# A change to a kernel

A Trainium2 kernel in raw Bass. Each change is traced through the code before it is run; then its result is given, and at the end why.

## The inputs

From the reference program:

~~~python
kernel_name = 'mk_decoder_preln_d2_seqx_r4_871ee4'
~~~

The reference program's inputs, by name, type and shape:

~~~text
x: float32 [8, 100, 256]
ctx_1024: float32 [8, 361, 256]
mask_BxS2_ik1: int32 [8, 361]
mask_BxS2_bk0: bool [8, 361]
L0_attn_Wq: float32 [256, 256]
L0_attn_bq: float32 [256]
L0_attn_Wk: float32 [256, 256]
L0_attn_bk: float32 [256]
L0_attn_Wv: float32 [256, 256]
L0_attn_bv: float32 [256]
L0_attn_Wo: float32 [256, 256]
L0_attn_bo: float32 [256]
L0_attn_pos_emb: float32 [1, 16, 250]
L0_xattn_Wq: float32 [256, 256]
L0_xattn_bq: float32 [256]
L0_xattn_Wk: float32 [256, 256]
L0_xattn_bk: float32 [256]
L0_xattn_Wv: float32 [256, 256]
L0_xattn_bv: float32 [256]
L0_ffn_Wr: float32 [256, 8]
L0_ffn_br: float32 [8]
L0_ffn_W1: float32 [8, 256, 256]
L0_ffn_b1: float32 [8, 256]
L0_ffn_W2: float32 [8, 256, 256]
L0_ffn_b2: float32 [8, 256]
L1_attn_W_aiv: float32 [256, 3072]
L1_attn_decay_bias: float32 [1024]
L1_attn_W_mix: float32 [1024, 256]
L1_attn_b_mix: float32 [256]
L1_xattn_Wq: float32 [256, 256]
L1_xattn_bq: float32 [256]
L1_xattn_Wk: float32 [256, 256]
L1_xattn_bk: float32 [256]
L1_xattn_Wv: float32 [256, 256]
L1_xattn_bv: float32 [256]
L1_xattn_Wo: float32 [256, 256]
L1_xattn_bo: float32 [256]
L1_ffn_weight: float32 [256, 256]
~~~

## The kernel

This version passes the check below. Parts that the changes do not touch are left out, as marked.

~~~python
from contextlib import ExitStack
import numpy as np
import concourse.bass as bass
from concourse import mybir
F32 = mybir.dt.float32
BF16 = mybir.dt.bfloat16
I32 = mybir.dt.int32
U32 = mybir.dt.uint32
U8 = mybir.dt.uint8
ALU = mybir.AluOpType
ACT = mybir.ActivationFunctionType
AX = mybir.AxisListType
B, T, D = 8, 100, 256
S = 361
H, DK = 16, 16
E = 8
N = B * T
CAP = N // E
P = 128
KT = D // P
HH = P // DK
G = 2
GB = B // G
GC = GB * T
EPS = 1e-5
MASKED = -1e30
REC = 1024
RT = REC // P
CHUNK = 64
TP = T + 1
FLOOR = 1e-10
NPOS = B + 1
SJ = [(0, 121), (121, 121), (242, 119)]
NJ = len(SJ)
PARTS = [(0, 0), (0, 1), (0, 2), (1, 0), (1, 1), (2, 0)]
ROW_MASK = len(PARTS) * DK
ROW_MAX = ROW_MASK + 1
KROWS = ROW_MAX + 3
HG = 4
VW = DK + 1
KSLOTS = 4
PSLOTS = 4
C_BQ0, C_BK0, C_BV0, C_BQX, C_BK1, C_BQ1, C_BV1, C_DEC, C_B1 = 0, 2, 4, 6, 8, 10, 12, 14, 22
NCB = C_B1 + 2 * E
R_BO0, R_BVX, R_BMIX, R_BO1 = range(4)
ROWBIAS = {0: R_BO0, 1: R_BVX, 3: R_BMIX, 4: R_BO1}
NBLOCKS = 6
def build(nc, a, out):
    ctx = ExitStack()
    with ctx:
        def sb(name, shape, dt=F32):
            return ctx.enter_context(nc.sbuf_tensor(name, shape, dt))
        def sem(name):
            return ctx.enter_context(nc.semaphore(name))
        def dram(name, shape, dt=F32):
            return nc.dram_tensor(name, shape, dt, kind="Internal").ap()
        PP = [ctx.enter_context(nc.psum_tensor(f"banks{i}", [P, 2, 512], F32)) for i in range(4)]
        PS = [PP[i // 2][:, i % 2] for i in range(8)]
        X = sb("X", [T, B, D])
        XN = sb("XN", [T, B, D])
        XT = sb("XT", [P, KT, N])
# ... lines 62 to 68 left out
        PICK = sb("PICK", [P, HG * VW])
# ... lines 70 to 73 left out
        CB = sb("CB", [P, NCB])
        RB = sb("RB", [T, 4, D])
        BR = sb("BR", [T, E])
# ... lines 77 to 79 left out
        DD = sb("DD", [P, B])
        CF = sb("CF", [P, NPOS])
        MW = 24 + HH + 24
        M = sb("M", [P, MW])
        PEM = sb("PEM", [P, NPOS, MW])
        SELT = sb("SELT", [P, B * KT, P])
        W0 = sb("W0", [P, 4, KT, D])
        WMIX = W0[:].rearrange("p a k d -> p (a k) d")
        WX = sb("WX", [P, 3, KT, D])
        WQK = sb("WQK", [P, KT, D])
        W4 = sb("W4", [P, 4, KT, D])
        WR = sb("WR", [P, KT, E])
        WF = sb("WF", [P, KT, D])
        WN = sb("WN", [P, KT, D])
# ... lines 94 to 101 left out
        CT = sb("CT", [P, KT, B * S])
        small = sb("small", [T, 14 * B * E])
        RA = sb("RA", [P, 8200])
        RBG = sb("RBG", [P, 2 * 3 * REC])
        RC = sb("RC", [P, 6500])
        RV = sb("RV", [P, B * NJ * H * VW])
        def part(region, at, *dims, dt=F32):
            n = int(np.prod(dims))
            words = n if dt != BF16 else (n + 1) // 2
            v = region[:, at:at + words]
            if dt != F32:
                v = v.bitcast(dt)
            names = "abcd"[:len(dims)]
            if len(dims) > 1:
                v = v.rearrange("p (" + " ".join(names) + ") -> p " + " ".join(names),
                                **dict(zip(names, dims)))
            return v
        R0 = part(RA, 0, 28 * T)
        O0 = part(RA, 2800, KT, N)
        K32 = [part(RA, 4400 + 3000 * i, KT, S) for i in range(2)]
        KP = [part(RA, 5124 + 1083 * i, 3, KT, S, dt=BF16) for i in range(2)]
        PB = [part(RC, 800 * i, B, T) for i in range(5)]
        GA = part(RC, 4000, B, T)
        AC = part(RC, 4800, B, T)
        AL = part(RC, 5600, B, T)
        MX = part(RC, 6400, T)
        RS = part(RA, 7290, T)
        QKV = [part(RV, 1600 * i, KT, N) for i in range(3)]
        CN = part(RBG, 0, NJ, B, D)
        QK = part(RC, 0, KT, N)
        PX = [part(RC, 1600 + 364 * i, S) for i in range(2)]
        PT1 = [part(RC, 2400 + 300 * i, NJ, T) for i in range(2)]
        PC = part(RC, 3000, KT, N)
        W1 = part(RA, 0, E, KT, D)
        W2 = part(RA, 4096, E, KT, D)
        HT = [part(RC, 200 * i, KT, CAP) for i in range(2)]
        EO = part(RC, 400, E, D)
        B2 = part(RC, 2448, E, D)
        WA = part(RBG, 0, KT, 3 * REC)
        DEC = part(RA, 0, RT, B, TP)
        UU = part(RC, 0, RT, B, TP)
        CTF = CT[:].rearrange("p k s -> p (k s)")
        SQ = [part(CTF, 808 * i, B, TP) for i in range(4)]
        CD = part(CTF, 808 * 4, B, TP)
        BT = [part(CTF, 808 * (5 + i), B, TP) for i in range(2)]
        V4 = part(RV, 0, B * NJ, H, VW)
        KS = [part(r, H * S // 2 * i, H, S, dt=BF16) for r in (RA, RBG) for i in range(2)]
        QS = part(RC, 0, H, N, dt=BF16)
        P4 = [part(CTF, 1600 * i, H * T) for i in range(3)] + [
            part(SELT[:].rearrange("p a b -> p (a b)"), 0, H * T)]
        QW = part(CTF, 4800, KT, GC)
        QP = part(WX[:].rearrange("p a k d -> p (a k d)"), 0, 3, KT, GC, dt=BF16)
        NM = sb("NM", [T, 2, H])
        NP = sb("NP", [T, 2, 3, H], BF16)
        NT = [sb(f"NT{i}", [3 * H, T], BF16) for i in range(2)]
        ONT = PS[7][:, 0:KT * T].rearrange("p (k t) -> p k t", k=KT)
        Y4 = PS[7][:, KT * T:KT * T + D]
        NPT = PS[7][0:3 * H, 460:460 + T // 2].bitcast(BF16)
        OS = part(WQK[:].rearrange("p k d -> p (k d)"), 0, HG * T)
        RC4 = sb("RC4", [T, H])
        ON = zrow[:].rearrange("p (h d) -> p h d", h=H)
        OT = [part(PEM[:].rearrange("p n x -> p (n x)"), KT * T * i, KT, T) for i in range(2)]
        def tiny(i, n=B * E):
            return small[:, i * B * E:i * B * E + n]
        def tbe(i):
            return tiny(i).rearrange("p (b e) -> p b e", b=B)
        def tb(i):
            return tiny(i, B)
# ... lines 170 to 176 left out
        ld_x = [sem(f"ld_x{g}") for g in range(G)]
        ld = {n: sem("ld_" + n) for n in ("cb", "w0", "pe", "ct", "cn", "wx", "w4", "rows", "masks",
                                          "wr", "wf", "w1", "w2", "b2", "wa", "wmix")}
        zero_st = sem("zero_st")
        ones_st = sem("ones_st")
        mask_st = sem("mask_st")
        k_st = [sem(f"k_st{i}") for i in range(2)]
        scat = sem("scat")
        xs_ld = [sem(f"xs_ld{g}") for g in range(G)]
        eo_st = sem("eo_st")
        gat = [sem(f"gat{b}") for b in range(B)]
        q_st = [[sem(f"q_st{g}{i}") for i in range(3)] for g in range(G)]
        qs_ld = [sem(f"qs_ld{g}") for g in range(G)]
# ... lines 190 to 192 left out
        nm_ld = [[sem(f"nm_{q}{i}") for i in range(2)] for q in ("sp", "pool")]
# ... lines 194 to 206 left out
        y_mm = sem("y_mm")
        x_new = sem("x_new")
        side_mm = sem("side_mm")
        side_out = sem("side_out")
# ... lines 211 to 283 left out
            def __init__(self, eng, semaphore):
                self.eng, self.sem, self.n = eng, semaphore, 0
            def __call__(self, ins):
                self.n += 1
                ins.then_inc(self.sem, 1)
                self.eng.wait_ge(self.sem, self.n)
        SIDE = ([("qk", 0)] + [("k", b) for b in range(3)] + [("f", 0)] + [("k", b) for b in range(3, B)]
                + [("v", b) for b in range(B)])
        SIDE_AT = {"cope": 3, "cope2": 4, "ln1": 6, "b1_0": 7, "b1_1": 8, "b1_3": 9, "b1_5": 10,
                   "b1_7": 11, "ln2": 12, "router": 13, "route": 16, "gather": 18}
        def side_items(point, done):
            n = SIDE_AT.get(point, 0)
            items = list(range(done[0], n))
            done[0] = max(done[0], n)
            return items
        UNITS = [(s, k) for odd in range(2) for k in range(KT) for s in range(odd, B, 2)]
        POOL_UNITS = [u for u in range(len(UNITS)) if u % 4 == 3]
        DVE_UNITS = [u for u in range(len(UNITS)) if u % 4 != 3]
        PSLOT = {u: i % 3 for i, u in enumerate(DVE_UNITS)} | {u: 3 + i % 2 for i, u in enumerate(POOL_UNITS)}
        SUM_POOL = [u for u in range(2 * B) if u % 3 == 1]
        SUM_DVE = [u for u in range(2 * B) if u % 3 != 1]
        SSLOT = {u: i % 3 for i, u in enumerate(SUM_DVE)} | {u: 3 + i % 2 for i, u in enumerate(SUM_POOL)}
        PAIRS = H // 2
        UNITS4 = HG * NJ
        TICKS = 2 * PAIRS
        PLAN = ([("maxima", 2 * i, i) for i in range(PAIRS)]
# ... lines 310 to 314 left out
        PLAN_END = TICKS * (B - 1) + 60
        ORDER = ("parts", "sums_tr", "normalise", "out_tr", "out_mm", "maxima", "scores", "weighted",
                 "os_evac", "add")
        def run_block4(**own):
            for tick in range(PLAN_END):
                for name in ORDER:
                    for n, at, x in PLAN:
                        b = (tick - at) // TICKS
                        if n == name and name in own and (tick - at) % TICKS == 0 and 0 <= b < B:
                            own[name](b, x)
        def load_queries(queue, g, i):
            queue.wait_ge(q_st[g][i], 16)
            for r, (_, qp) in enumerate(PARTS):
                if qp == i:
                    queue.dma_start(QS[DK * r:DK * r + DK, :, GC * g:GC * g + GC],
                                    q_parts[qp, :, GC * g:GC * g + GC].rearrange("(h d) s -> d h s", d=DK)
                                    ).then_inc(qs_ld[g], 16)
        def load_maxima(queue, b, i):
            queue.dma_start(QS[ROW_MAX + i:ROW_MAX + i + 1, :, b * T:b * T + T],
                            NT[b % 2][H * i:H * i + H]).then_inc(nm_ld[i == 2][b % 2], 16)
        def aiv_pair(i):
            return (i + 2) % 4
        def y_before(L):
            return B * (L - (1 if L > 2 else 0))
        def sum_keys(dve, v, u, used, done_sem):
            dve.wait_ge(used, u + 1)
            v.tensor_reduce(O0[:, u % KT, (u // KT) * T:(u // KT) * T + T],
                            PB[SSLOT[u]].rearrange("p s t -> p t s"), AX.X, ALU.add).then_inc(done_sem, 1)
        block = ctx.enter_context(nc.Block())
        @block.sync
        def _(sp):
# ... lines 346 to 349 left out
            def weights(dst, names, s):
                for i, n in enumerate(names):
                    sp.dma_start(dst[:, i], a[n].rearrange("(k p) n -> p k n", p=P)).then_inc(s, 16)
# ... lines 353 to 370 left out
            sp.dma_start(slots_in.rearrange("(e c) d -> c e d", c=CAP),
                         zrow[:].unsqueeze(1).broadcast_to([T, E, D])).then_inc(zero_st, 16)
            sp.dma_start(zeros_d, zrow[:, 0:D // 4]).then_inc(zero_st, 16)
            sp.dma_start(ones_d, onesb[:]).then_inc(ones_st, 16)
            sp.wait_ge(masks_ready, 2)
            sp.dma_start(mask_d, mk4[:]).then_inc(mask_st, 16)
            for b in range(B):
                sp.wait_ge(k_split, b + 1)
                for i in range(3):
                    sp.dma_start(k_parts[i, :, b, :].rearrange("(k p) s -> p k s", p=P),
                                 KP[b % 2][:, i]).then_inc(k_st[b % 2], 16)
            for i in range(2):
                sp.wait_ge(k_st[i], 16 * 3 * GB)
            sp.wait_ge(x_new, B)
            sp.dma_start(W1, a["L0_ffn_W1"].rearrange("e (k p) n -> p e k n", p=P)).then_inc(ld["w1"], 16)
            sp.dma_start(W2, a["L0_ffn_W2"].rearrange("e (k p) n -> p e k n", p=P)).then_inc(ld["w2"], 16)
            sp.dma_start(WMIX, a["L1_attn_W_mix"].rearrange("(k p) n -> p k n", p=P)).then_inc(ld["wmix"], 16)
            sp.wait_ge(x_new, 2 * B)
            sp.dma_start(B2, a["L0_ffn_b2"].unsqueeze(0).broadcast_to([P, E, D])).then_inc(ld["b2"], 16)
            sp.dma_start(WA, a["L1_attn_W_aiv"].rearrange("(k p) n -> p k n", p=P)).then_inc(ld["wa"], 16)
            sp.wait_ge(scat, 16 * B)
            for g in range(G):
                sp.dma_start(XN[:, GB * g:GB * g + GB],
                             slots_in.rearrange("(e c) d -> c e d", c=CAP)[:, GB * g:GB * g + GB]
                             ).then_inc(xs_ld[g], 16)
            for e in range(0, E, 2):
                sp.wait_ge(eo_out, e + 2)
                sp.dma_start(slots_out.rearrange("(e c) d -> c e d", c=CAP)[:, e:e + 2],
                             EO[0:CAP, e:e + 2]).then_inc(eo_st, 16)
            heads = "(h d) s -> d h s"
            def load_keys(b):
                s = b % KSLOTS
                if b < KSLOTS:
                    sp.dma_start(KS[s][KROWS:P], zero_rows(P - KROWS, S)).then_inc(ks_zero, 16)
                for r, (kp, _) in enumerate(PARTS):
                    sp.dma_start(KS[s][DK * r:DK * r + DK], k_parts[kp, :, b, :].rearrange(heads, d=DK)
                                 ).then_inc(ks_ld[s], 16)
                sp.dma_start(KS[s][ROW_MASK:ROW_MASK + 1],
                             mask_d[b:b + 1].unsqueeze(1).broadcast_to([1, H, S])).then_inc(ks_ld[s], 16)
                ones = ones_d.rearrange("a b -> (a b)")[0:S].unsqueeze(0).unsqueeze(0)
                sp.dma_start(KS[s][ROW_MAX:KROWS], ones.broadcast_to([3, H, S])).then_inc(ks_ld[s], 16)
            def zero_rows(rows, n):
                z = zeros_d.rearrange("a b -> (a b)").bitcast(BF16)[0:H * n]
                return z.rearrange("(o h n) -> o h n", o=1, h=H).broadcast_to([rows, H, n])
            def store_queries(g, i):
                sp.dma_start(q_parts[i, :, GC * g:GC * g + GC].rearrange("(k p) n -> p k n", p=P),
                             QP[:, i]).then_inc(q_st[g][i], 16)
            sp.wait_ge(zero_st, 32)
            sp.wait_ge(ones_st, 16)
            sp.wait_ge(mask_st, 16)
            sp.wait_ge(aiv_mm, 3 * RT)
            load_keys(2)
            load_keys(3)
            sp.wait_ge(state, RT)
# ... lines 425 to 450 left out
            for b in range(B):
                sp.wait_ge(x_new, B * (NBLOCKS - 1) + b + 1)
                sp.dma_start(out[b], X[:, b, :]).then_inc(out_st, 16)
            sp.wait_ge(out_st, 16 * B)
            sp.wait_ge(zero_st, 32)
        @block.gpsimd
        def _(pool):
            gp = nc.gpsimd
            link = Link(pool, pool_link)
            NQ = ALU.not_equal
# ... lines 461 to 474 left out
            def rsqrt(L):
                for g in range(G):
                    pool.wait_ge(var_ready, G * L + g + 1)
                    gp.tensor_tensor(rstd[:, GB * g:GB * g + GB], ve[:, GB * g:GB * g + GB], mhalf[:],
                                     ALU.pow).then_inc(rstd_ready, 1)
            rsqrt(0)
            pool.wait_ge(ld["pe"], 16)
            link(gp.tensor_tensor(DD[:], PE9[:, 1:NPOS], PE9[:, 0:B], ALU.subtract))
            gp.tensor_copy(CF[:, 0:1], PE9[:, 0:1])
# ... lines 484 to 490 left out
            gp.affine_select(out=sv, in_=sv, compare_op=NQ, fill=1.0, base=0,
                             pattern=[[-HH, B * KT], [-1, HH], [0, DK]], channel_multiplier=1
                             ).then_inc(consts, 1)
            def bias(L):
                if L in ROWBIAS:
                    pool.wait_ge(xn_ready, B * L + B)
                    pool.wait_ge(ld["rows"], 32)
                    gp.tensor_tensor(X[:], X[:], RB[:, ROWBIAS[L]].unsqueeze(1).broadcast_to([T, B, D]),
                                     ALU.add).then_inc(bias_added, 1)
            def split_key(b):
                if b >= 2:
                    pool.wait_ge(k_st[b % 2], 16 * 3 * (b // 2))
                pool.wait_ge(side_out, SIDE.index(("k", b)) + 1)
                k32, parts = K32[b % 2], KP[b % 2]
                link(gp.tensor_tensor(k32, k32, parts[:, 0], ALU.subtract))
                link(gp.tensor_copy(parts[:, 1], k32))
                gp.tensor_tensor(parts[:, 2], k32, parts[:, 1], ALU.subtract).then_inc(k_split, 1)
            pool.wait_ge(qkv_out, 8)
            q0, k0 = QKV[1], QKV[0]
            for i, u in enumerate(POOL_UNITS):
                s, k = UNITS[u]
                if i >= 2:
                    pool.wait_ge(prod_used, POOL_UNITS[i - 2] + 1)
                gp.tensor_tensor(PB[PSLOT[u]], k0[:, k].rearrange("p (s t) -> p s t", s=B),
                                 q0[:, k, s * T:s * T + T].unsqueeze(1).broadcast_to([P, B, T]),
# ... lines 516 to 527 left out
            gp.affine_select(out=pv, in_=pv, compare_op=NQ, fill=1.0, base=0,
                             pattern=[[-32, HG], [-1, VW]], channel_multiplier=1
                             ).then_inc(consts, 1)
            pool.wait_ge(ld["masks"], 32)
            gp.tensor_scalar(mkx[:], mki[:], 0, MASKED, ALU.is_equal, ALU.mult).then_inc(masks_ready, 1)
            gp.tensor_scalar(mk4[:], mk8[:], 0, MASKED, ALU.is_equal, ALU.mult).then_inc(masks_ready, 1)
            for b in range(3):
                split_key(b)
            bias(0)
            for i, u in enumerate(SUM_POOL):
                s, k = u // KT, u % KT
                w = PB[SSLOT[u]].rearrange("p s t -> p (s t)")
                pool.wait_ge(spread_used, u + 1)
                for n in (4 * T, 2 * T):
                    link(gp.tensor_tensor(w[:, 0:n], w[:, 0:n], w[:, n:2 * n], ALU.add))
                gp.tensor_tensor(O0[:, k, s * T:s * T + T], w[:, 0:T], w[:, T:2 * T], ALU.add
                                 ).then_inc(sum_pool, 1)
            rsqrt(1)
            pool.wait_ge(spread_used, 2 * B)
            gp.memset(V4[:, :, :, DK:VW], 1.0).then_inc(v_ones, 1)
            split_key(3)
            bias(1)
            for b in range(4, B):
                split_key(b)
            rsqrt(2)
            pool.wait_ge(slots_ready, 1)
            pool.wait_ge(zero_st, 32)
            for b in range(B):
                pool.wait_ge(xg_ready, b + 1)
                gp.indirect_dma_start(
                    slots_in, bass.IndirectOffsetOnAxis(ap=tb(11).bitcast(U32)[:, b:b + 1], axis=0),
                    XN[:, b, :], None, bounds_check=N - 1, oob_is_err=False).then_inc(scat, 16)
            pool.wait_ge(eo_st, 16 * E // 2)
            pool.wait_ge(xst_ready, 4)
            for b in range(B):
                gp.indirect_dma_start(
                    XN[:, b, :], None, slots_out,
                    bass.IndirectOffsetOnAxis(ap=tb(12).bitcast(U32)[:, b:b + 1], axis=0)
                ).then_inc(gat[b], 16)
            rsqrt(3)
            pool.wait_ge(side_mm, len(SIDE))
            gp.memset(DEC[:, :, :, 0:1], 0.0)
            gp.memset(UU[:, :, :, 0:1], 0.0)
            for t in BT:
                link(gp.memset(t, 0.0))
            gp.memset(BT[0][:, :, 0:1], 1.0 / FLOOR)
            gp.memset(BT[1][:, :, 0:1], 1.0 / FLOOR).then_inc(pads, 1)
            bias(3)
            for j in range(RT):
                pool.wait_ge(clamped, j + 1)
                if j >= 4:
                    pool.wait_ge(u_done, j - 3)
                gp.tensor_tensor(SQ[j % 4], DEC[:, j], DEC[:, j], ALU.mult).then_inc(squares, 1)
            rsqrt(4)
            bias(4)
            pool.wait_ge(q4_out, 4)
            link(gp.tensor_tensor(QW, QW, QP[:, 0], ALU.subtract))
            gp.tensor_copy(QP[:, 1], QW).then_inc(q4_split1, 1)
            pool.wait_ge(q4_split1, 1)
            gp.tensor_tensor(QP[:, 2], QW, QP[:, 1], ALU.subtract).then_inc(q4_split1, 1)
            for b in range(B):
                i = b % 2
                pool.wait_ge(mx_out, PAIRS * (b + 1))
                if b >= 2:
                    pool.wait_ge(np_tr, b - 1)
                link(gp.tensor_copy(NP[:, i, 0], NM[:, i]))
                link(gp.tensor_tensor(NM[:, i], NM[:, i], NP[:, i, 0], ALU.subtract))
                link(gp.tensor_copy(NP[:, i, 1], NM[:, i]))
                gp.tensor_tensor(NP[:, i, 2], NM[:, i], NP[:, i, 1], ALU.subtract).then_inc(np_ready, 1)
                pool.wait_ge(np_out, b + 1)
                load_maxima(pool, b, 2)
            rsqrt(5)
        @block.scalar
        def _(act):
# ... lines 602 to 604 left out
            def xt_out(tr, first, ready, groups=range(G)):
                for g in groups:
                    act.wait_ge(tr, first + g + 1)
                    sc.activation(XT[:, :, GC * g:GC * g + GC], PP[g][:, :, 0:GC], ACT.Copy
                                  ).then_inc(ready, KT)
            def side(point):
                for i in side_items(point, done):
                    kind, b = SIDE[i]
                    act.wait_ge(side_mm, i + 1)
                    if kind == "qk":
                        act.wait_ge(ld["cb"], 16)
                        sc.activation(WQK[:].rearrange("p k d -> p (k d)"), PS[6][:], ACT.Copy)
                        sc.activation(BQ16[:], PS[7][:, 0:KT], ACT.Copy, scale=1 / 16)
                        sc.activation(BQ4[:], CB[:, C_BQ1:C_BQ1 + KT], ACT.Copy, scale=1 / 4
                                      ).then_inc(side_out, 1)
                    elif kind == "k":
                        if b >= 2:
                            act.wait_ge(k_split, b - 1)
                        if b >= 2:
                            act.wait_ge(k_st[b % 2], 16 * 3 * (b // 2))
                        for k in range(KT):
                            c = CB[:, C_BK1 + k:C_BK1 + k + 1]
                            sc.activation(K32[b % 2][:, k], PS[6 + k][:, 0:S], ACT.Identity, bias=c)
                            ins = sc.activation(KP[b % 2][:, 0, k], PS[6 + k][:, 0:S], ACT.Identity, bias=c)
                        ins.then_inc(side_out, 1)
                    elif kind == "f":
                        sc.activation(fs[:, 1:2], PS[7][:, 0:1], ACT.Copy).then_inc(side_out, 1)
                    else:
                        act.wait_ge(v_ones, 1)
                        d = V4[:, NJ * b:NJ * b + NJ, :, 0:DK]
                        n0, n2 = SJ[0][1], SJ[2][1]
                        sc.activation(d[0:n0, 0:2], PS[6][0:n0, :].rearrange("p (j h d) -> p j h d", j=2, h=H),
                                      ACT.Copy)
                        sc.activation(d[0:n2, 2], PS[7][0:n2, 0:D].rearrange("p (h d) -> p h d", h=H),
                                      ACT.Copy).then_inc(side_out, 1)
            xt_out(xn_tr, 0, xt_ready)
            act.wait_ge(ld["cb"], 16)
            for i in range(12):
# ... lines 643 to 645 left out
                sc.activation(QKV[w][:, m, GC * g:GC * g + GC], PS[4 + i % 2][:, 0:GC], ACT.Identity,
                              bias=CB[:, c:c + 1]).then_inc(qkv_out, 1)
            act.wait_ge(prod_used, len(UNITS))
            for g in range(G):
# ... lines 650 to 655 left out
            for n in range(1, B):
                sc.activation(R0[:, at:at + (B - n) * T], GA[:, 0:B - n].rearrange("p s t -> p (s t)"),
                              ACT.Relu, bias=negn[:, n:n + 1]).then_inc(relus, 1)
                at += (B - n) * T
            side("cope")
            act.wait_ge(shifted, 1)
            sc.activation(AL, AL, ACT.Exp).then_inc(exp0, 1)
            side("cope2")
            xt_out(xn_tr, G, xt_ready, [0])
            side("ln1")
            xt_out(xn_tr, G, xt_ready, [1])
            for i in range(4):
                g, m = i // 2, i % 2
                act.wait_ge(qk_mm, i + 1)
                sc.activation(QK[:, m, GC * g:GC * g + GC], PS[4 + m][:, 0:GC], ACT.Identity,
                              bias=BQ16[:, m:m + 1], scale=1 / 16).then_inc(qk_out, 1)
            for i in range(B + 1):
                if i < B:
# ... lines 674 to 678 left out
                if i >= 1:
# ... lines 680 to 684 left out
                    bank = PS[2][:, 0:NJ * T].rearrange("p (j t) -> p j t", j=NJ)
                    sc.activation(PT1[b % 2][0:n0, 0:2], bank[0:n0, 0:2], ACT.Copy).then_inc(pt_out, 1)
                    sc.activation(PT1[b % 2][0:n2, 2], bank[0:n2, 2], ACT.Copy).then_inc(pt_out, 1)
                side(f"b1_{i}")
            xt_out(xn_tr, 2 * G, xt_ready, [0])
# ... lines 690 to 692 left out
            act.wait_ge(rt_shift, 1)
            sc.activation(tiny(3), tiny(2), ACT.Exp).then_inc(rt_exp, 1)
            side("route")
            xt_out(xs_tr, 0, xst_ready)
# ... lines 697 to 738 left out
            def exps(b, u):
                w = UNITS4 * b + u
                j, g = u // HG, u % HG
                slot = (NJ * b + j) % PSLOTS
                act.wait_ge(st_mm, w + 1)
                if NJ * b + j >= PSLOTS and g == 0:
                    act.wait_ge(pv_mm, HG * (NJ * b + j - PSLOTS + 1))
                n = SJ[j][1]
                sc.activation(P4[slot][0:n, g * HG * T:(g + 1) * HG * T], PS[4 + w % 2][0:n, 0:HG * T],
                              ACT.Exp).then_inc(st_exp, 1)
            def parts_out(b, _):
                act.wait_ge(np_tr, b + 1)
                if b >= 2:
                    act.wait_ge(nm_ld[0][b % 2], 16 * 2 * (b // 2))
                    act.wait_ge(nm_ld[1][b % 2], 16 * (b // 2))
                sc.activation(NT[b % 2][:], NPT, ACT.Copy).then_inc(np_out, 1)
            def os_evac(b, _):
                act.wait_ge(pv_mm, UNITS4 * (b + 1))
                if b >= 1:
                    act.wait_ge(os_tr, b)
                sc.activation(OS, PS[6][:, 0:HG * T], ACT.Copy).then_inc(os_out, 1)
            def ot_evac(b, _):
                act.wait_ge(on_tr, b + 1)
                if b >= 2:
                    act.wait_ge(y_mm, y_before(4) + b - 1)
                for k in range(KT):
                    c = C_BV1 + k
                    ins = sc.activation(OT[b % 2][:, k], ONT[:, k], ACT.Identity, bias=CB[:, c:c + 1])
                ins.then_inc(ot_out, 1)
# ... lines 768 to 770 left out
        def _(pe):
            mm = nc.tensor.matmul
            done = [0]
            def transposes(first, g, tr=xn_tr):
                for j in range(GB):
                    b = GB * g + j
                    if first is not None:
                        pe.wait_ge(xn_ready, first + b + 1)
                    for k in range(KT):
                        ins = nc.tensor.transpose(PS[2 * g + k][:, j * T:j * T + T],
                                                  XN[:, b, k * P:(k + 1) * P], identf[0:T, 0:T])
                ins.then_inc(tr, 1)
            def project(r, lhs, rhs, bank):
                if bank is None:
                    bank = PS[4 + r % 2]
                    if r >= 2:
                        pe.wait_ge(x_new, r - 1)
                for k in range(KT):
                    ins = mm(bank[0:T, 0:D], lhs(k), rhs(k), start=(k == 0), stop=(k == KT - 1))
                ins.then_inc(y_mm, 1)
            def side(point):
                for i in side_items(point, done):
                    kind, b = SIDE[i]
                    if i >= 1:
                        pe.wait_ge(side_out, i)
                    if kind == "qk":
                        pe.wait_ge(ld["wx"], 48)
                        pe.wait_ge(ld["cb"], 16)
                        for m in range(KT):
                            for k in range(KT):
                                mm(PS[6][:, m * D:(m + 1) * D], WX[:, 0, k, m * P:(m + 1) * P], WX[:, 1, k, :],
                                   start=(k == 0), stop=(k == KT - 1))
                        for m in range(KT):
                            for k in range(KT):
                                ins = mm(PS[7][:, m:m + 1], WX[:, 1, k, m * P:(m + 1) * P],
                                         CB[:, C_BQX + k:C_BQX + k + 1], start=(k == 0), stop=(k == KT - 1))
                    elif kind == "k":
                        pe.wait_ge(ld["w4"], 64)
                        pe.wait_ge(ld["ct"], 32)
                        for m in range(KT):
                            for k in range(KT):
                                ins = mm(PS[6 + m][:, 0:S], W4[:, 0, k, m * P:(m + 1) * P],
                                         CT[:, k, b * S:(b + 1) * S], start=(k == 0), stop=(k == KT - 1))
                    elif kind == "f":
                        pe.wait_ge(asum, 1)
                        pe.wait_ge(x_new, B)
                        ins = mm(PS[7][:, 0:1], onesf[:], fs[:, 3:4], start=True, stop=True)
                    else:
                        if b == 0:
                            pe.wait_ge(v_ones, 1)
                        for j, (s0, n) in enumerate(SJ):
                            o = PS[6][0:n, j * D:(j + 1) * D] if j < 2 else PS[7][0:n, 0:D]
                            for k in range(KT):
                                ins = mm(o, CT[:, k, b * S + s0:b * S + s0 + n], W4[:, 1, k, :],
                                         start=(k == 0), stop=(k == KT - 1))
                    ins.then_inc(side_mm, 1)
# ... lines 827 to 841 left out
            pe.wait_ge(xt_ready, KT * G)
            def cope(n):
                bank, c0 = (PS[2], n * T) if n < 5 else (PS[3], (n - 5) * T)
                for odd in range(2):
                    for k in range(KT):
                        x0 = 24 - (16 * odd + HH * k)
                        for c in range(4):
                            s = 2 * c + odd
                            ins = mm(bank[32 * c:32 * c + 32, c0:c0 + T], PEM[:, n, x0:x0 + 32],
                                     QKV[1][:, k, s * T:s * T + T], start=(odd == 0 and k == 0),
                                     stop=(odd == 1 and k == 1))
                ins.then_inc(cope_mm, 1)
# ... lines 854 to 866 left out
                             start=(odd == 0 and k == 0), stop=(odd == 1 and k == 1))
                ins.then_inc(prod_used, 1)
                if u % 2 == 0:
                    cope(u // 2)
            cope(NPOS - 1)
            side("cope")
            side("cope2")
            def project0(b):
                units = range(KT * b + KT)
                pe.wait_ge(sum_dve, sum(u in SUM_DVE for u in units))
                if any(u in SUM_POOL for u in units):
                    pe.wait_ge(sum_pool, sum(u in SUM_POOL for u in units))
                if b >= 2:
                    pe.wait_ge(x_new, b - 1)
                project(b, lambda k: O0[:, k, b * T:b * T + T], lambda k: W0[:, 3, k, :], PS[6 + b % 2])
            pe.wait_ge(probs0, 1)
            pe.wait_ge(consts, 4)
            pe.wait_ge(qkv_out, 12)
            pe.wait_ge(side_out, SIDE_AT["cope2"])
            for u in range(KT * B):
                if u >= 3:
                    pe.wait_ge(spread_used, u - 2)
                for g in range(G):
                    ins = mm(PS[2 * (u % 3) + g][:, 0:GC], SELT[:, u],
                             AL[:, GB * g:GB * g + GB].rearrange("p s t -> p (s t)"), start=True, stop=True)
# ... lines 892 to 948 left out
            transposes(2 * B, 1)
            pe.wait_ge(x_new, 2 * B)
            pe.wait_ge(ld["wr"], 16)
            for b in range(B):
# ... lines 953 to 993 left out
            def aiv(i, g):
                j, w = i // 3, i % 3
                for k in range(KT):
                    c = w * REC + j * P
                    ins = mm(PS[2 * aiv_pair(i) + g][:, 0:GC], WA[:, k, c:c + P], XT[:, k, GC * g:GC * g + GC],
                             start=(k == 0), stop=(k == KT - 1))
                return ins
# ... lines 1001 to 1049 left out
            def maxima(b, i):
                if i == 0:
                    pe.wait_ge(ks_ld[b % KSLOTS], 16 * 8 * (b // KSLOTS + 1))
                    pe.wait_ge(qs_ld[b // GB], 16 * 6)
                w = PAIRS * b + i
                if w >= 2:
                    pe.wait_ge(mx_out, w - 1)
                for c in range(2):
                    h = 2 * i + c
                    ins = mm(PP[w % 2][0:T, c, 0:S], QS[:, h, b * T:b * T + T],
                             KS[b % KSLOTS][:, h, :], start=True, stop=True)
                ins.then_inc(mx_mm, 1)
            def parts_tr(b, _):
                pe.wait_ge(np_ready, b + 1)
                if b >= 1:
                    pe.wait_ge(np_out, b)
                if b >= 2:
                    pe.wait_ge(on_ready, b - 1)
                nc.tensor.transpose(NPT, NP[:, b % 2].rearrange("p i h -> p (i h)"), identb[0:T, 0:T]
                                    ).then_inc(np_tr, 1)
# ... lines 1070 to 1085 left out
            def weighted(b, u):
                j, g = u // HG, u % HG
                n = SJ[j][1]
                if u == 0 and b >= 1:
                    pe.wait_ge(os_out, b)
                pe.wait_ge(st_exp, UNITS4 * b + u + 1)
                for c in range(4):
                    h = HG * g + c
                    ins = mm(PS[6][32 * c:32 * c + VW, g * T:g * T + T], V4[0:n, NJ * b + j, h, :],
                             P4[(NJ * b + j) % PSLOTS][0:n, h * T:h * T + T],
                             start=(u == 0), stop=(j == NJ - 1), skip_group_check=True)
                ins.then_inc(pv_mm, 1)
            def sums_tr(b, _):
                pe.wait_ge(os_out, b + 1)
                pe.wait_ge(np_out, min(B, b + 2))
                if b >= 1:
                    pe.wait_ge(x_new, 4 * B + b)
                for g in range(HG):
                    ins = mm(PS[7][0:T, g * HG * VW:(g + 1) * HG * VW], OS[:, g * T:g * T + T], PICK[:],
                             start=True, stop=True)
                ins.then_inc(os_tr, 1)
            def out_tr(b, _):
                pe.wait_ge(on_ready, b + 1)
                pe.wait_ge(np_out, min(B, b + 3))
                for k in range(KT):
                    ins = nc.tensor.transpose(ONT[:, k], zrow[:][:, k * P:(k + 1) * P], identf[0:T, 0:T])
                ins.then_inc(on_tr, 1)
            def out_mm(b, _):
                pe.wait_ge(ot_out, b + 1)
                project(4 * B + b, lambda k: OT[b % 2][:, k], lambda k: W4[:, 3, k, :], Y4)
# ... lines 1116 to 1126 left out
        def _(dve):
            v = nc.vector
            link = Link(dve, dve_link)
            def stats(L, b):
                if L == 0:
                    dve.wait_ge(ld_x[b // GB], 16)
                else:
                    dve.wait_ge(x_new, B * (L - 1) + b + 1)
                v.bn_stats(st6[:, b], X[:, b]).then_inc(stats_done, 1)
            def aggregate(L, b):
                dve.wait_ge(stats_done, B * L + b + 1)
                v.bn_aggr(mv[:, b], st6[:, b]).then_inc(aggregated, 1)
            def variance(L, g):
                sl = slice(GB * g, GB * g + GB)
                dve.wait_ge(aggregated, B * L + GB * (g + 1))
                v.tensor_scalar(ve[:, sl], mv[:, sl, 1], EPS, None, ALU.add).then_inc(var_ready, 1)
            def norm(L, g):
                dve.wait_ge(rstd_ready, G * L + g + 1)
                for b in range(GB * g, GB * g + GB):
                    v.tensor_scalar(XN[:, b], X[:, b], mv[:, b, 0:1], rstd[:, b:b + 1], ALU.subtract, ALU.mult
                                    ).then_inc(xn_ready, 1)
# ... lines 1148 to 1164 left out
            def add(L, b, bank):
                dve.wait_ge(y_mm, y_before(L) + b + 1)
                if b == 0:
                    dve.wait_ge(bias_added, sum(l in ROWBIAS for l in range(L + 1)))
                v.tensor_tensor(X[:, b], X[:, b], bank[0:T, 0:D], ALU.add).then_inc(x_new, 1)
                after(L, b)
# ... lines 1171 to 1198 left out
            def coef(n, keys):
                bank, c0 = (PS[2], n * T) if n < 5 else (PS[3], (n - 5) * T)
                return bank[:, c0:c0 + T].unsqueeze(1).broadcast_to([P, keys, T])
# ... lines 1202 to 1270 left out
            RL, DF, EX, OH, VM = tbe(5), tbe(2), tbe(3), tbe(6), tbe(7)
# ... lines 1272 to 1291 left out
            GATE, POS, KEEP, SL = tb(1), tb(4), tb(10), tb(13)
# ... lines 1293 to 1317 left out
            def flat(t):
                return t.rearrange("p b t -> p (b t)")
            def inputs(j):
                dve.wait_ge(roots, j + 1)
                v.scalar_tensor_tensor(out=flat(UU[:, j]), in0=flat(SQ[j % 4]), scalar=1e-4, in1=flat(UU[:, j]),
                                       op0=ALU.max, op1=ALU.mult).then_inc(u_done, 1)
                dve.wait_ge(u_done, j + 1)
                v.tensor_tensor_scan(flat(UU[:, j]), flat(DEC[:, j]), flat(UU[:, j]), 0.0, ALU.mult, ALU.add
                                     ).then_inc(state, 1)
# ... lines 1327 to 1370 left out
            def row_max(b, i):
                w = PAIRS * b + i
                dve.wait_ge(mx_mm, w + 1)
                if i == 0 and b >= 2:
                    dve.wait_ge(np_ready, b - 1)
                v.tensor_reduce(NM[:, b % 2, 2 * i:2 * i + 2], PP[w % 2][0:T, :, 0:S], AX.X, ALU.max, negate=True
                                ).then_inc(mx_out, 1)
            def normalise(b, _):
                dve.wait_ge(os_tr, b + 1)
                if b >= 1:
                    dve.wait_ge(on_tr, b)
                o = PS[7][0:T, 0:H * VW].rearrange("p (h w) -> p h w", h=H)
                link(v.reciprocal(RC4[:], o[:, :, DK]))
                v.tensor_tensor(ON, o[:, :, 0:DK], RC4[:].unsqueeze(2).broadcast_to([T, H, DK]), ALU.mult
                                ).then_inc(on_ready, 1)
# ... lines 1386 to 1388 left out
_OUT = (B, T, D)
def kernel(**inputs):
# ... lines 1391 to 1394 left out
    def cols(v):
        return v.reshape(-1, P).T
# ... lines 1397 to 1414 left out
    for n, v in laid.items():
        v = np.ascontiguousarray(v)
        arrays["in_" + n] = v
        aps[n] = nc.dram_tensor("in_" + n, v.shape, mybir.dt.from_np(v.dtype), kind="ExternalInput").ap()
    out = nc.dram_tensor("out_x", _OUT, F32, kind="ExternalOutput").ap()
# ... lines 1420 to 1423 left out
~~~

## The check

Each version is built for the chip and then run in the instruction-level simulator with its race detector on. The run must end, and the outputs must be finite and agree with the reference within bounds. A version can fail by a data race, a semaphore race, a deadlock, NaN or inf, wrong values, a read of memory that it has not written, or a refusal by the build. The simulator fills memory that was never written with NaN and refuses most reads of bytes that still belong to an earlier tile. The race detector takes semaphore waits and drains, with what follows from them, as order. Queue order serves between TensorE's matmuls and transposes, except in the row-tile case below; on another engine it does not order a compute instruction's write after an earlier compute instruction's read, whatever the distance. It also counts as data races, when nothing orders them, two engines on one PSUM bank and 32-partition quadrant, reads included; two matmuls from different row tiles of one tiling mode into one bank and quadrant; and two Pool instructions in which different Q7 cores both read or both write the same 16 partitions, the cores being counted from each operand's start partition. A wait on an engine's compute instruction covers its earlier compute instructions. Most reads of SBUF or PSUM bytes last written under another tensor's name are refused, padding included.

## Change 1, to the kernel above

~~~diff
--- before.py
+++ after.py
@@ -120,6 +120,9 @@
         O0 = part(RA, 2800, KT, N)
         K32 = [part(RA, 4400 + 3000 * i, KT, S) for i in range(2)]
         KP = [part(RA, 5124 + 1083 * i, 3, KT, S, dt=BF16) for i in range(2)]
+        for r, at in ((SELT[:].rearrange("p a b -> p (a b)"), 0), (RC, 4600)):
+            K32.append(part(r, at, KT, S))
+            KP.append(part(r, at + KT * S, 3, KT, S, dt=BF16))
         PB = [part(RC, 800 * i, B, T) for i in range(5)]
         GA = part(RC, 4000, B, T)
         AC = part(RC, 4800, B, T)
@@ -180,7 +183,7 @@
         zero_st = sem("zero_st")
         ones_st = sem("ones_st")
         mask_st = sem("mask_st")
-        k_st = [sem(f"k_st{i}") for i in range(2)]
+        k_st = [sem(f"k_st{i}") for i in range(4)]
         scat = sem("scat")
         xs_ld = [sem(f"xs_ld{g}") for g in range(G)]
         eo_st = sem("eo_st")
@@ -287,10 +290,10 @@
                 self.n += 1
                 ins.then_inc(self.sem, 1)
                 self.eng.wait_ge(self.sem, self.n)
-        SIDE = ([("qk", 0)] + [("k", b) for b in range(3)] + [("f", 0)] + [("k", b) for b in range(3, B)]
-                + [("v", b) for b in range(B)])
-        SIDE_AT = {"cope": 3, "cope2": 4, "ln1": 6, "b1_0": 7, "b1_1": 8, "b1_3": 9, "b1_5": 10,
-                   "b1_7": 11, "ln2": 12, "router": 13, "route": 16, "gather": 18}
+        SIDE = ([("qk", 0)] + [("k", b) for b in range(3)] + [("f", 0)] + [("k", b) for b in range(3, 6)]
+                + [("v", 0), ("v", 1), ("k", 6), ("k", 7)] + [("v", b) for b in range(2, B)])
+        SIDE_AT = {"cope": 3, "ln1": 5, "b1_0": 6, "b1_2": 7, "b1_4": 8, "b1_6": 9, "ln2": 10,
+                   "router": 11, "route": 14, "gather": 18}
         def side_items(point, done):
             n = SIDE_AT.get(point, 0)
             items = list(range(done[0], n))
@@ -332,6 +335,8 @@
         def load_maxima(queue, b, i):
             queue.dma_start(QS[ROW_MAX + i:ROW_MAX + i + 1, :, b * T:b * T + T],
                             NT[b % 2][H * i:H * i + H]).then_inc(nm_ld[i == 2][b % 2], 16)
+        def k_buffer(b):
+            return b % 2 if b < 6 else b - 4
         def aiv_pair(i):
             return (i + 2) % 4
         def y_before(L):
@@ -374,13 +379,15 @@
             sp.dma_start(ones_d, onesb[:]).then_inc(ones_st, 16)
             sp.wait_ge(masks_ready, 2)
             sp.dma_start(mask_d, mk4[:]).then_inc(mask_st, 16)
-            for b in range(B):
+            def store_keys(b):
                 sp.wait_ge(k_split, b + 1)
                 for i in range(3):
                     sp.dma_start(k_parts[i, :, b, :].rearrange("(k p) s -> p k s", p=P),
-                                 KP[b % 2][:, i]).then_inc(k_st[b % 2], 16)
+                                 KP[k_buffer(b)][:, i]).then_inc(k_st[k_buffer(b)], 16)
+            for b in range(6):
+                store_keys(b)
             for i in range(2):
-                sp.wait_ge(k_st[i], 16 * 3 * GB)
+                sp.wait_ge(k_st[i], 16 * 3 * 3)
             sp.wait_ge(x_new, B)
             sp.dma_start(W1, a["L0_ffn_W1"].rearrange("e (k p) n -> p e k n", p=P)).then_inc(ld["w1"], 16)
             sp.dma_start(W2, a["L0_ffn_W2"].rearrange("e (k p) n -> p e k n", p=P)).then_inc(ld["w2"], 16)
@@ -393,7 +400,10 @@
                 sp.dma_start(XN[:, GB * g:GB * g + GB],
                              slots_in.rearrange("(e c) d -> c e d", c=CAP)[:, GB * g:GB * g + GB]
                              ).then_inc(xs_ld[g], 16)
+            store_keys(6)
             for e in range(0, E, 2):
+                if e == 2:
+                    store_keys(7)
                 sp.wait_ge(eo_out, e + 2)
                 sp.dma_start(slots_out.rearrange("(e c) d -> c e d", c=CAP)[:, e:e + 2],
                              EO[0:CAP, e:e + 2]).then_inc(eo_st, 16)
@@ -415,6 +425,8 @@
             def store_queries(g, i):
                 sp.dma_start(q_parts[i, :, GC * g:GC * g + GC].rearrange("(k p) n -> p k n", p=P),
                              QP[:, i]).then_inc(q_st[g][i], 16)
+            for i in (2, 3):
+                sp.wait_ge(k_st[i], 16 * 3)
             sp.wait_ge(zero_st, 32)
             sp.wait_ge(ones_st, 16)
             sp.wait_ge(mask_st, 16)
@@ -498,10 +510,11 @@
                     gp.tensor_tensor(X[:], X[:], RB[:, ROWBIAS[L]].unsqueeze(1).broadcast_to([T, B, D]),
                                      ALU.add).then_inc(bias_added, 1)
             def split_key(b):
-                if b >= 2:
-                    pool.wait_ge(k_st[b % 2], 16 * 3 * (b // 2))
+                i = k_buffer(b)
+                if i == b % 2 and b >= 2:
+                    pool.wait_ge(k_st[i], 16 * 3 * (b // 2))
                 pool.wait_ge(side_out, SIDE.index(("k", b)) + 1)
-                k32, parts = K32[b % 2], KP[b % 2]
+                k32, parts = K32[i], KP[i]
                 link(gp.tensor_tensor(k32, k32, parts[:, 0], ALU.subtract))
                 link(gp.tensor_copy(parts[:, 1], k32))
                 gp.tensor_tensor(parts[:, 2], k32, parts[:, 1], ALU.subtract).then_inc(k_split, 1)
@@ -531,7 +544,7 @@
             pool.wait_ge(ld["masks"], 32)
             gp.tensor_scalar(mkx[:], mki[:], 0, MASKED, ALU.is_equal, ALU.mult).then_inc(masks_ready, 1)
             gp.tensor_scalar(mk4[:], mk8[:], 0, MASKED, ALU.is_equal, ALU.mult).then_inc(masks_ready, 1)
-            for b in range(3):
+            for b in range(2):
                 split_key(b)
             bias(0)
             for i, u in enumerate(SUM_POOL):
@@ -545,9 +558,9 @@
             rsqrt(1)
             pool.wait_ge(spread_used, 2 * B)
             gp.memset(V4[:, :, :, DK:VW], 1.0).then_inc(v_ones, 1)
-            split_key(3)
+            split_key(2)
             bias(1)
-            for b in range(4, B):
+            for b in range(3, 6):
                 split_key(b)
             rsqrt(2)
             pool.wait_ge(slots_ready, 1)
@@ -557,6 +570,8 @@
                 gp.indirect_dma_start(
                     slots_in, bass.IndirectOffsetOnAxis(ap=tb(11).bitcast(U32)[:, b:b + 1], axis=0),
                     XN[:, b, :], None, bounds_check=N - 1, oob_is_err=False).then_inc(scat, 16)
+            split_key(6)
+            split_key(7)
             pool.wait_ge(eo_st, 16 * E // 2)
             pool.wait_ge(xst_ready, 4)
             for b in range(B):
@@ -566,6 +581,8 @@
                 ).then_inc(gat[b], 16)
             rsqrt(3)
             pool.wait_ge(side_mm, len(SIDE))
+            for i in (2, 3):
+                pool.wait_ge(k_st[i], 16 * 3)
             gp.memset(DEC[:, :, :, 0:1], 0.0)
             gp.memset(UU[:, :, :, 0:1], 0.0)
             for t in BT:
@@ -618,14 +635,14 @@
                         sc.activation(BQ4[:], CB[:, C_BQ1:C_BQ1 + KT], ACT.Copy, scale=1 / 4
                                       ).then_inc(side_out, 1)
                     elif kind == "k":
-                        if b >= 2:
+                        buf = k_buffer(b)
+                        if buf == b % 2 and b >= 2:
                             act.wait_ge(k_split, b - 1)
-                        if b >= 2:
-                            act.wait_ge(k_st[b % 2], 16 * 3 * (b // 2))
+                            act.wait_ge(k_st[buf], 16 * 3 * (b // 2))
                         for k in range(KT):
                             c = CB[:, C_BK1 + k:C_BK1 + k + 1]
-                            sc.activation(K32[b % 2][:, k], PS[6 + k][:, 0:S], ACT.Identity, bias=c)
-                            ins = sc.activation(KP[b % 2][:, 0, k], PS[6 + k][:, 0:S], ACT.Identity, bias=c)
+                            sc.activation(K32[buf][:, k], PS[6 + k][:, 0:S], ACT.Identity, bias=c)
+                            ins = sc.activation(KP[buf][:, 0, k], PS[6 + k][:, 0:S], ACT.Identity, bias=c)
                         ins.then_inc(side_out, 1)
                     elif kind == "f":
                         sc.activation(fs[:, 1:2], PS[7][:, 0:1], ACT.Copy).then_inc(side_out, 1)
@@ -660,7 +677,6 @@
             side("cope")
             act.wait_ge(shifted, 1)
             sc.activation(AL, AL, ACT.Exp).then_inc(exp0, 1)
-            side("cope2")
             xt_out(xn_tr, G, xt_ready, [0])
             side("ln1")
             xt_out(xn_tr, G, xt_ready, [1])
@@ -807,13 +823,14 @@
                     elif kind == "k":
                         pe.wait_ge(ld["w4"], 64)
                         pe.wait_ge(ld["ct"], 32)
+                        if b == 2:
+                            pe.wait_ge(x_new, B)
                         for m in range(KT):
                             for k in range(KT):
                                 ins = mm(PS[6 + m][:, 0:S], W4[:, 0, k, m * P:(m + 1) * P],
                                          CT[:, k, b * S:(b + 1) * S], start=(k == 0), stop=(k == KT - 1))
                     elif kind == "f":
                         pe.wait_ge(asum, 1)
-                        pe.wait_ge(x_new, B)
                         ins = mm(PS[7][:, 0:1], onesf[:], fs[:, 3:4], start=True, stop=True)
                     else:
                         if b == 0:
@@ -870,7 +887,6 @@
                     cope(u // 2)
             cope(NPOS - 1)
             side("cope")
-            side("cope2")
             def project0(b):
                 units = range(KT * b + KT)
                 pe.wait_ge(sum_dve, sum(u in SUM_DVE for u in units))
@@ -882,7 +898,7 @@
             pe.wait_ge(probs0, 1)
             pe.wait_ge(consts, 4)
             pe.wait_ge(qkv_out, 12)
-            pe.wait_ge(side_out, SIDE_AT["cope2"])
+            pe.wait_ge(side_out, SIDE_AT["cope"])
             for u in range(KT * B):
                 if u >= 3:
                     pe.wait_ge(spread_used, u - 2)
~~~

### Trace

**Step 1. The diff, hunk by hunk.**
- K32/KP: buffer 2 goes in SELT from word 0, buffer 3 in RC from word 4600.
- `k_st`: four semaphores instead of two.
- SIDE/SIDE_AT: k6 and k7 move after v0 and v1, "cope2" goes, points renumbered.
- `k_buffer(b)`: b%2 below 6, otherwise 2 and 3.
- SP: `store_keys` 0 to 5, then waits of 144; 6 after the XN loads, 7 at e == 2; waits on k_st[2], k_st[3] before key loads.
- Pool: splits at 0,1 / 2 / 3,4,5 / 6,7; two k_st waits before the DEC/UU memsets.
- ACT: side "k" uses `buf`; "cope2" call removed.
- PE: k2 waits `x_new >= B`, f no longer does; "cope2" removed; spread waits for side_out 3.

**Step 2. Sizes.** K32 takes KT*S = 722 words and KP takes 2166 bf16 = 1083 words. Buffer 2 is SELT 0..1805 of 2048. Buffer 3 is RC 4600..6405 of 6500. Both fit. The bf16 views are of the same tensors, so no foreign name appears. Two more semaphores are added; the total cannot be formed from the printed lines, and the growth is small.

**Step 3. Side indices.** The new list is qk 0, k0 1, k1 2, k2 3, f 4, k3 5, k4 6, k5 7, v0 8, v1 9, k6 10, k7 11, v2..v7 12..17, 18 in all. Points: cope runs 0-2, ln1 runs k2 and f, b1_0 k3, b1_2 k4, b1_4 k5, b1_6 v0, ln2 v1, router k6, route k7 v2 v3, gather v4..v7. All 18 are run. f keeps index 4, so any wait on its position keeps its meaning. ACT calls `side(f"b1_{i}")` for every i; the PE calls in block 1 are left out.

**Step 4. Banks 6 and 7 around project0.** Can project0 write PS[6] before k1 is evacuated? PE waits `side_out >= 3`, which is k1's evacuation, before the spreads. Can k2 overwrite a project0 result? `if b == 2: pe.wait_ge(x_new, B)` puts it behind all eight adds. f follows k2 and waits `side_out >= 4`, so its PS[7] write is behind both. Dropping its own x_new wait loses nothing.

**Step 5. Buffers 0 and 1.** k2 on ACT waits k_split 1 and k_st[0] 48; k3 waits 2 and k_st[1] 48; k4 waits 3 and 96; k5 waits 4 and 96. `split_key` repeats the k_st waits. Store 2 needs k_split 3, so split 2, which waited k_st[0] 48; increments of different rounds do not mix. SP's final 16*3*3 = 144 equals three stores of three DMAs. W1 and W2 then load over RA 0..8192 with buffers 0 and 1 drained and x_new at B.

**Step 6. Could Pool and ACT block each other?** Pool: splits 0 and 1 need side_out 3, from "cope". bias(0) then no longer waits on k2, which matters because k2 waits on x_new, and add(0,0) waits on bias_added. With the old `range(3)` that would be a cycle; the diff moves split 2 past the sums, rsqrt(1) and v_ones. rsqrt(1) needs the LN1 variance, which comes from x_new. Split 2 needs side_out 4, done at ln1 with k_split 1. ACT's k4 at b1_2 needs split 2 and store 2; Pool has nothing of block 1 before it. k5 at b1_4 needs split 3, after bias(1), which waits only for xn_ready 16 and the rows. v0 needs v_ones, set before split 2. No cycle.

**Step 7. The late pair.** Pool issues the scatters, then split 6 (side_out 11, at router) and split 7 (side_out 12, at route). ACT's k6 and k7 take no k_split wait, since 6 and 7 map to 2 and 3. SP waits scat, loads XN, waits k_split 7, then after e = 0 waits k_split 8. Does split 7 wait on anything SP has yet to do? ACT's route side comes before `xt_out(xs_tr...)`, and PE's k7 needs only side_out 11. Pool waits for eo_st only after both splits. PE's router and route calls are left out, but V items already ran at those points on banks 6 and 7.

**Step 8. First writes to SELT and RC.** ACT writes SELT at k6. The readers are the spread matmuls on PE; ACT waits side_mm 11, a later PE instruction, and that wait covers them. In RC 4600..6405 lay GA's tail (4000..4800), AC, AL (to 6400) and MX's first five words. These belong to block 0, and PE's k2 waited x_new B, so k7's side_mm follows those readers. PC ends at 4600 exactly, B2 at 4496, EO at 2448, HT at 400. No live neighbour overlaps.

**Step 9. Reuse of RC by UU.** UU spans 6464 words, 808 per j. The stores read KP[3] at 5322..6405, which are j = 6 and 7. K32[3], at 4600..5322, is read only by Pool. Can an evacuation into UU[:, 6] overtake the store? rsqrt(3) comes before Pool's k_st waits, so aiv matmuls may start early. Pool's memsets, pads and every `squares` increment come after the k_st[3] wait. `inputs(j)` needs roots, hence squares, for earlier j, and the aiv banks rotate over four pairs, so an evacuation for j = 6 sits behind earlier ones. Whether the evacuating engine waits for pads or roots first is in left-out lines; no printed line shows a race.

**Step 10. Reuse of SELT, and DRAM.** P4[3] is written by `exps` after st_mm, thus after the key loads. SP waits k_st[2] and k_st[3] at 48 before `load_keys(2)`, so this also orders the k_parts stores 6 and 7 before their reads. QS over RC comes after block 3, behind the squares. CT is overlaid by SQ and BT only after `side_mm >= 18`, so k6 and k7 read intact context.

**Step 11. Operands.** Pool reads and writes only SBUF in the split, at the same start partition; each link wait orders the chain. ACT's two outputs per k are SBUF from PSUM. Loop names `r` and `at` in build do not shadow anything read later: `at` in ACT is assigned there by `at +=`, so it is local.

**Step 12. Weighing.** Every printed buffer handover closes. The riskiest access is the store from KP[3] against UU for j = 6, 7, closed on the Pool side by `pool.wait_ge(k_st[i], 16 * 3)` before pads and squares. What remains is risk in unseen lines: the UU evacuation's wait and PE's side calls in block 1. The forecast is that the version passes.

Verdict before the run: it passes the check (chance of passing: 84 in 100).

### Result

The version passed the check.

## Why change 1 passed

A near version failed with a data race:

~~~text
PsumBankConflict: PSUM bank conflict (core 0): PE WRITE(banks3) and the earlier DVE READ(banks3) both use PSUM bank 7, partitions 0-31, and nothing orders them: the earlier instruction is DVE instruction #120 and engine PE is only synchronized with DVE instructions through #119.
Prior Instruction I-4018 : DVE TensorTensor wait:S[y_mm]>=8 out=[dt.float32@X_set+1792:[[2048, 100], [1, 256]]] in=[dt.float32@X_set+1792:[[2048, 100], [1, 256]], dt.float32@banks3_set+512:[[1024, 100], [1, 256]]] op=AluOpType.add  update:S[x_new]++1
[cut]
~~~

From that version to this one:

~~~diff
--- before.py
+++ after.py
@@ -582,4 +582,6 @@
             rsqrt(3)
             pool.wait_ge(side_mm, len(SIDE))
+            for i in (2, 3):
+                pool.wait_ge(k_st[i], 16 * 3)
             gp.memset(DEC[:, :, :, 0:1], 0.0)
             gp.memset(UU[:, :, :, 0:1], 0.0)
@@ -634,12 +636,12 @@
                                       ).then_inc(side_out, 1)
                     elif kind == "k":
-                        i = k_buffer(b)
-                        if i == b % 2 and b >= 2:
+                        buf = k_buffer(b)
+                        if buf == b % 2 and b >= 2:
                             act.wait_ge(k_split, b - 1)
-                            act.wait_ge(k_st[i], 16 * 3 * (b // 2))
+                            act.wait_ge(k_st[buf], 16 * 3 * (b // 2))
                         for k in range(KT):
                             c = CB[:, C_BK1 + k:C_BK1 + k + 1]
-                            sc.activation(K32[i][:, k], PS[6 + k][:, 0:S], ACT.Identity, bias=c)
-                            ins = sc.activation(KP[i][:, 0, k], PS[6 + k][:, 0:S], ACT.Identity, bias=c)
+                            sc.activation(K32[buf][:, k], PS[6 + k][:, 0:S], ACT.Identity, bias=c)
+                            ins = sc.activation(KP[buf][:, 0, k], PS[6 + k][:, 0:S], ACT.Identity, bias=c)
                         ins.then_inc(side_out, 1)
                     elif kind == "f":
@@ -822,4 +824,6 @@
                         pe.wait_ge(ld["w4"], 64)
                         pe.wait_ge(ld["ct"], 32)
+                        if b == 2:
+                            pe.wait_ge(x_new, B)
                         for m in range(KT):
                             for k in range(KT):
@@ -828,5 +832,4 @@
                     elif kind == "f":
                         pe.wait_ge(asum, 1)
-                        pe.wait_ge(x_new, B)
                         ins = mm(PS[7][:, 0:1], onesf[:], fs[:, 3:4], start=True, stop=True)
                     else:
~~~

The easiest place to break was the reuse of PS[6] and PS[7] after `project0`. Its results lie in `PS[6 + b % 2]`, and `project0(7)` itself waits only for `x_new` 6, so DVE adds may still be reading when PE goes on. In the new order k2 is the next side item and writes `PS[6 + m]`, while f follows it. The line that keeps this right is `if b == 2: pe.wait_ge(x_new, B)`: all eight block-0 adds are complete before k2 writes. f waits for `side_out` 4, k2's evacuation, so it needs no `x_new` wait of its own.

The near version had that wait in f, after k2. Its message names a DVE add with `y_mm`>=8 on `X_set+1792` (7 * 256, so b = 7), reading `banks3_set+512`, which is PS[7], against a PE write in bank 7. The PE instruction is not named; likely it is k2's matmul at m = 1. The rule comes from the message, and the Trainium skill's PSUM page agrees: two engines on one bank and quadrant need an order.

The other guard, the Pool waits on `k_st[2]` and `k_st[3]`, precedes the `UU` memsets over KP[3]. What happens without it alone was not run.

On a chip. No chip run of this version is shown, and a pass in the simulator leaves that open.

The trace in hindsight. The forecast was right. Step 4 decided it: it closed the PS[6]/PS[7] reuse with the same wait that the near version lacked before k2. Step 7 is false in "PE's k7 needs only side_out 11": k7 also waits for `ld["w4"]` 64 and `ld["ct"]` 32, which changes nothing in the outcome. Steps 3, 7, 9 and 10 rested partly on left-out lines: PE's block-1 side calls, its router and route calls, the UU evacuation and the order of QS after block 3. The pass settles these for the simulator. Step 12 ranked KP[3] against UU as the riskiest access; the near run shows the bank reuse of step 4 as a fault that was really met.

To carry over. When side work on shared PSUM banks is reordered, check that the wait for the banks' last readers stands before the item that now writes them first, not before the item that used to carry it.
